# A change to a kernel

A Trainium2 kernel in raw Bass. Each change is traced through the code before it is run; then its result is given, and at the end why.

## The inputs

From the reference program:

~~~python
kernel_name = 'mk_decoder_postln_d1_seqx_r8_7f6edc'
~~~

The reference program's inputs, by name, type and shape:

~~~text
x: float32 [8, 256, 128]
ctx_1024: float32 [8, 512, 128]
L0_attn_W_DKV: float32 [128, 32]
L0_attn_W_UK: float32 [32, 128]
L0_attn_W_UV: float32 [32, 128]
L0_attn_W_UQ: float32 [128, 128]
L0_attn_W_O: float32 [128, 128]
L0_xattn_w_q: float32 [128, 128]
L0_xattn_w_k: float32 [128, 128]
L0_xattn_w_v: float32 [128, 128]
L0_xattn_w_o: float32 [128, 128]
L0_ffn_Wg: float32 [128, 8]
L0_ffn_W1: float32 [8, 128, 256]
L0_ffn_W2: float32 [8, 256, 128]
~~~

## The kernel

This version passes the check below. Parts that the changes do not touch are left out, as marked.

~~~python
from contextlib import ExitStack
import concourse.bass as bass
from concourse import mybir
F32 = mybir.dt.float32
F32R = mybir.dt.float32r
BF16 = mybir.dt.bfloat16
ALU = mybir.AluOpType
ACT = mybir.ActivationFunctionType
AX = mybir.AxisListType
P = 128
B, T, D = 8, 256, 128
TC = 512
H, HD = 16, 8
E, HID = 8, 256
QT = T // P
NT = B * QT
SCALE = float(HD) ** -0.5
LN_EPS = 1e-5
TOPW_EPS = 1e-8
GATE = 17
MASKED = -1e30
KV = 512
VW = 32
ROW_M = 4 * HD
class Phase:
    def __init__(self, n, causal, keys, batches_per_step, ahead, item0, unit0, bank0, step0, batch0):
# ... lines 27 to 31 left out
        self.S = B // batches_per_step
# ... lines 33 to 42 left out
        self.x_before = {}
    def item(self, i, j):
        return i * self.G + (self.item0 + j)
    def units(self, i, j):
        return i * (self.G * self.UN) + (self.unit0 + j * self.UN)
    def banks(self, i, j):
        return i * (self.G * self.MB) + (self.bank0 + j * self.MB)
# ... lines 50 to 64 left out
    def events(self, i, j, hh, main, nxt, prev):
# ... lines 66 to 81 left out
        for after, slot, name in ((2, 3, "ctx_T"), (3, 2, "out_proj"), (4, 3, "x_T")):
# ... lines 83 to 85 left out
        return ev
    def count(self, i, main, nxt, prev):
        return sum(len(self.events(i, j, hh, main, nxt, prev)) for j in range(self.G) for hh in range(4))
    def x_start(self, i):
# ... lines 90 to 92 left out
        return i * full + (self.x_before[1] - full)
    def slots_of_step(self, i, main, nxt, prev):
        x, n = self.x_start(i), 0
        for j in range(self.G):
# ... lines 97 to 102 left out
def run_steps(eng, first, second, step):
    step(first, -1, False, first, None)
    step(first, 0, True, first, None)
    with eng.Fori(1, first.S - 1) as i:
        step(first, i, True, first, first)
    step(first, first.S - 1, True, second, first)
    step(second, 0, True, second, first)
    with eng.Fori(1, second.S - 2) as i:
        step(second, i, True, second, second)
    step(second, second.S - 2, True, second, second)
    step(second, second.S - 1, True, None, second)
    step(second, second.S, False, None, second)
def count_events(first, second, x):
    for ph, other in ((first, None), (second, first)):
        for i in range(-1 if ph is first else 0, ph.S + (ph is second)):
            ph.x_before[i] = x
            nxt = ph if i < ph.S - 1 else second if ph is first else None
            x += ph.count(i, 0 <= i < ph.S, nxt, None if i < 0 else ph if i > 0 else other)
    return x
def run_blocks(eng, block):
    block(0)
    with eng.Fori(1, 4) as tb:
        block(tb)
def wait(eng, sem, value):
    if not isinstance(value, int) or value > 0:
        eng.wait_ge(sem, value)
def decoder_layer(nc, x_tok_d, kvT_d, wdkvT_d, wuk_d, wuv_d, self_wq_d, self_wo_d,
                  cross_wq_d, cross_wk_d, cross_wv_d, cross_wo_d, wg_d, w1_d, w2_d, out_d):
    SELF = Phase(0, True, T, 2, 3, 0, 0, 0, 0, 0)
    items, units, banks = B * 4, B * 4 * SELF.UN, B * 4 * SELF.MB
    CROSS = Phase(1, False, TC, 1, 2, items, units, banks, SELF.S, B)
    XN = count_events(SELF, CROSS, 1)
    ALL_UNITS, ALL_BANKS = units + B * 4 * CROSS.UN, banks + B * 4 * CROSS.MB
    ctx = ExitStack()
    with ctx:
        def sb(name, shape, dt=F32):
            return ctx.enter_context(nc.sbuf_tensor(name, shape, dt))
        def pb(name, shape):
            return ctx.enter_context(nc.psum_tensor(name, shape, F32))
        def sem(name):
            return ctx.enter_context(nc.semaphore(name))
        x_tok = sb("x_tok", [P, NT, D])
        xT = sb("xT", [P, B * T])
# ... lines 146 to 149 left out
        w_gate = sb("w_gate", [P, E])
        w1 = sb("w1", [P, E, HID])
        w2 = sb("w2", [P, E, 2, D])
        ident = sb("ident", [P, P])
# ... lines 154 to 157 left out
        k_stack = sb("k_stack", [P, 8192], F32R)
        q_stack = sb("q_stack", [P, 8192], F32R)
# ... lines 160 to 169 left out
        xn = sb("xn", [P, QT, D])
        stats = sb("stats", [P, 4, 6])
        mv = sb("mv", [P, 4, 2])
        rstd = sb("rstd", [P, 4])
        minus_half = sb("minus_half", [P, 4])
        relu = sb("relu", [P, 2, 2, 512])
        act2 = sb("act2", [P, 2, 2, 512])
        lg_sb = sb("lg_sb", [E, 512])
        lmax = sb("lmax", [P, 4])
        lsub = sb("lsub", [P, 4, E])
        lexp = sb("lexp", [P, 4, E])
        lsum = sb("lsum", [P, 4])
        lrec = sb("lrec", [P, 4])
        gp = sb("gp", [P, 4, 2 * E])
        top = sb("top", [P, 4, E])
        rest = sb("rest", [P, 4, 2 * E])
        comb = sb("comb", [P, 4, E])
        acc = sb("acc", [P, 4, D])
        res = sb("res", [P, 4, D])
        ps_s = pb("ps_s", [P, 2, 1024])
        ps_m = pb("ps_m", [P, 2, 512])
        ps_u = pb("ps_u", [P, 512])
        ps_x = pb("ps_x", [P, 512])
        k_scr = [nc.dram_tensor("k_scr_s", (SELF.S, 4, P, KV), F32).ap(),
                 nc.dram_tensor("k_scr_c", (CROSS.S, 4, P, KV), F32).ap()]
        q_scr = [nc.dram_tensor("q_scr_s", (SELF.S, 4, P, SELF.qcols), F32).ap(),
                 nc.dram_tensor("q_scr_c", (CROSS.S, 4, P, CROSS.qcols), F32).ap()]
# ... lines 197 to 201 left out
        ffn_loaded = sem("ffn_loaded")
# ... lines 203 to 205 left out
        qk_done = sem("qk_done")
        exp_done = sem("exp_done")
        masked = sem("masked")
        max_done = sem("max_done")
        max_read = sem("max_read")
        q_row_zero = sem("q_row_zero")
# ... lines 212 to 214 left out
        u_turned, u_divided = sem("u_turned"), sem("u_divided")
        x_full = sem("x_full")
        x_read = sem("x_read")
# ... lines 218 to 220 left out
        v_spread = sem("v_spread")
        rden_done = sem("rden_done")
        ln_chain = sem("ln_chain")
        mv_ready = sem("mv_ready")
        rstd_chain = sem("rstd_chain")
        x_new = sem("x_new")
        lg_done, lg_read, lt_done, lt_sub, lt_exp = (sem("lg_done"), sem("lg_read"), sem("lt_done"),
                                                     sem("lt_sub"), sem("lt_exp"))
        gate_chain = sem("gate_chain")
        h_done, relu_done, sq_done = sem("h_done"), sem("relu_done"), sem("sq_done")
        y_done, acc_chain = sem("y_done"), sem("acc_chain")
        fin_chain, fin_mv, fin_rstd = sem("fin_chain"), sem("fin_mv"), sem("fin_rstd")
        fin_done = sem("fin_done")
        stored = sem("stored")
        def apart(eng):
            eng.sem_inc(taken, 1)
        W = {SELF: w_self, CROSS: w_cross}
        def k_view(ph, slot_item, hh):
            n = (4 * slot_item + hh) * ph.keys
            return k_stack[:, n:n + ph.keys]
        def q_view(ph, slot_item, hh, q0=0, q1=T):
            n = (4 * slot_item + hh) * T
            return q_stack[:, n + q0:n + q1]
        block = ctx.enter_context(nc.Block())
        @block.sync
        def _(sp):
# ... lines 247 to 249 left out
            sp.dma_start(kvT[:, :], kvT_d[0]).then_inc(kv_loaded, 16)
            def step(ph, i, main, nxt, prev):
                for j, hh, evs in ph.slots_of_step(i, main, nxt, prev):
                    for name, eph, ei, arg, x in evs:
                        if name == "max_T":
                            sp.wait_ge(x_read, x + 1)
                            c = (arg % eph.G) * 4 * T
                            sp.dma_start(q_stack[ROW_M:ROW_M + 1, c:c + 4 * T].bitcast(F32),
                                         mx_row[:, arg % 2, :].bitcast(F32)).then_inc(mx_loaded[arg % 2], 16)
                        if name in ("K", "Q"):
                            sp.wait_ge(x_read, x + 1)
                            apart(sp)
                            scr = (k_scr if name == "K" else q_scr)[eph.n][ei + arg]
                            parts, cols = (k_parts, KV) if name == "K" else (q_parts, eph.qcols)
                            order = "(rep hl) p k -> rep p hl k" if name == "K" else "(hl rep) p k -> rep p hl k"
                            dst = scr.rearrange(order, rep=2)
                            for rep in range(2):
                                sp.dma_start(dst[rep], parts[:, :, 0:cols].bitcast(F32))\
                                  .then_inc(k_spilled if name == "K" else q_spilled, 16)
                        if name == "V" and not (eph is CROSS and isinstance(ei, int) and ei + arg == CROSS.S - 1):
                            sp.wait_ge(x_full, x + 1)
                            apart(sp)
                            sp.dma_start(kvT[:, :], kvT_d[ei + (arg + eph.step0 + 1)]).then_inc(kv_loaded, 16)
                    if nxt and (j, hh) in ph.load_at:
                        slot = ph.load_at.index((j, hh))
                        nph, ni = (ph, i + 1) if nxt is ph else (nxt, 0)
                        if main:
                            sp.wait_ge(qk_done, ph.units(i, (slot + 1) * (ph.G // ph.slots)))
                            apart(sp)
                        elif slot == 0:
                            sp.wait_ge(const_done, 1)
                            sp.wait_ge(q_stack_zero, 1)
                        if slot == 0:
                            sp.wait_ge(k_spilled, (i + (2 + ph.step0)) * 32)
                            sp.wait_ge(q_spilled, (i + (2 + ph.step0)) * 32)
                            apart(sp)
                        for scr, stack, width in ((k_scr, k_stack, nph.keys), (q_scr, q_stack, T)):
                            if nph is SELF:
                                bb, h0 = slot // 2, (slot % 2) * 8
                                cols = 8 * width
                                src = scr[0][ni].rearrange("r (d h) k -> (r d) h k", d=HD)\
                                    [:, h0:h0 + 8, bb * width:(bb + 1) * width]
                            else:
                                cols = 4 * width
                                src = scr[1][ni, :, 32 * slot:32 * slot + 32, :]\
                                    .rearrange("r (d h) k -> r d (h k)", d=HD)
                            sp.dma_start(stack[0:4 * HD, slot * cols:(slot + 1) * cols].bitcast(F32), src)\
                              .then_inc(stack_loaded[nph.n][slot], 16)
# ... lines 298 to 305 left out
        def _(pool):
# ... lines 307 to 324 left out
            def normalise(y, out, tiles, chain, base, done):
                apart(pool)
                pool.tensor_scalar(rstd[:, 0:tiles], mv[:, 0:tiles, 1], LN_EPS, 1.0, ALU.add, ALU.mult)\
                    .then_inc(chain, 1)
                pool.wait_ge(chain, base + 1)
                pool.tensor_tensor(rstd[:, 0:tiles], rstd[:, 0:tiles], minus_half[:, 0:tiles], ALU.pow)\
                    .then_inc(chain, 1)
                pool.wait_ge(chain, base + 2)
                apart(pool)
                for t in range(tiles):
                    pool.tensor_scalar(out[:, t, :], y[:, t, :], mv[:, t, 0:1], rstd[:, t:t + 1],
                                       ALU.subtract, ALU.mult).then_inc(done, 1)
            def step(ph, i, main, nxt, prev):
                for j in range(ph.G):
                    w = ph.item(i, j)
                    if j == 0 and main:
                        pool.wait_ge(x_read, ph.x_start(i))
                        wait(pool, pv_done, w)
                        apart(pool)
                        pool.tensor_scalar(v_aug[:, :, :, 0:HD],
                                           v_new[:, :, :].rearrange("p c (h d) -> p c h d", d=HD),
                                           1.0, 0.0, ALU.mult, ALU.add).then_inc(v_spread, 1)
                        pool.wait_ge(v_spread, i + (ph.step0 + 1))
                    if main and ph.causal:
                        pool.wait_ge(exp_done, ph.units(i, j + 1))
                        apart(pool)
                        pr = probs[:, j % 2, 0:2048].rearrange("p (b q) -> p b q", q=256)[:, :, 0:P]
                        pool.affine_select(out=pr, in_=pr, compare_op=ALU.is_ge, fill=0.0, base=0,
                                           pattern=[[0, 8], [1, P]], channel_multiplier=-1)\
                            .then_inc(masked, 1)
                    if main:
                        pool.wait_ge(qk_done, ph.units(i, j + 1))
                        apart(pool)
                        if ph.causal:
                            pool.wait_ge(masked, w + 1)
                            apart(pool)
                        c = j * 4 * T
                        pool.memset(q_stack[ROW_M:ROW_M + 1, c:c + 4 * T].bitcast(F32), 0.0).then_inc(q_row_zero, 1)
                        pool.wait_ge(q_row_zero, w + 1)
                    last = ph.earlier(i, j, 3, main, prev)
                    if last and last[2] % 4 == 3:
                        bph, bi, bj = last
                        bn = bi * bph.bps + (bph.batch0 + bj // 4)
                        pool.wait_ge(mv_ready, bn + 1)
                        normalise(y_sb, xn, QT, rstd_chain, bn * 2, x_new)
                        pool.wait_ge(x_new, bn * QT + QT)
            run_steps(pool, SELF, CROSS, step)
            def block_(tb):
                for e in range(E):
                    n = tb * (2 * E) + 2 * e
                    for c in range(2):
                        pool.wait_ge(relu_done, n + (c + 1))
                        wait(pool, y_done, tb * E + (e - 1))
                        pool.tensor_tensor(act2[:, e % 2, c, :], relu[:, e % 2, c, :], relu[:, e % 2, c, :],
                                           ALU.mult).then_inc(sq_done, 1)
                pool.wait_ge(fin_mv, tb * 4 + 4)
                wait(pool, stored, tb * 16)
                normalise(acc, res, 4, fin_rstd, tb * 2, fin_done)
            run_blocks(pool, block_)
        @block.scalar
        def _(act):
            def copy(out, in_):
                return nc.scalar.activation(out, in_, ACT.Copy)
            act.dma_start(w_self[:, 0, :], self_wq_d).then_inc(w_loaded, 16)
            act.dma_start(w_self[:, 3, :], self_wo_d).then_inc(w_loaded, 16)
            act.dma_start(x_tok[:, :, :], x_tok_d.rearrange("(t p) d -> p t d", p=P)).then_inc(x_loaded, 16)
            for n, d in enumerate((cross_wq_d, cross_wk_d, cross_wv_d, cross_wo_d)):
                act.dma_start(w_cross[:, n, :], d).then_inc(w_loaded, 16)
            act.dma_start(w_gate[:, :], wg_d).then_inc(ffn_loaded, 16)
            act.dma_start(w1[:, :, :], w1_d).then_inc(ffn_loaded, 16)
            act.dma_start(w2[:, :, :, :], w2_d).then_inc(ffn_loaded, 16)
            act.wait_ge(x_full, 1)
            copy(w_self[:, 1:3, :].rearrange("p a b -> p (a b)"), ps_x[:, 0:2 * D]).then_inc(x_read, 1)
            def step(ph, i, main, nxt, prev):
                for j, hh, evs in ph.slots_of_step(i, main, nxt, prev):
                    w = ph.item(i, j)
                    if main and hh % ph.UH == 0:
                        u = hh // ph.UH
                        act.wait_ge(qk_done, ph.units(i, j) + (u + 1))
                        if hh == 0:
                            wait(act, pv_done, w - 1)
                        if ph.causal:
                            nc.scalar.activation(
                                probs[:, j % 2, u * 1024:u * 1024 + 1024]
                                .rearrange("p (h c) -> p h c", h=2)[:, :, 0:384],
                                ps_s[:, u % 2, :].rearrange("p (h c) -> p h c", h=2)[:, :, 0:384],
                                ACT.Exp, scale=SCALE).then_inc(exp_done, 1)
                        else:
                            nc.scalar.activation(probs[:, j % 2, hh * 1024:hh * 1024 + 1024], ps_s[:, u % 2, :],
                                                 ACT.Exp, scale=SCALE).then_inc(exp_done, 1)
                    if hh == 3 and ph.earlier(i, j, 1, main, prev):
                        act.wait_ge(pv_done, w)
                        wait(act, u_turned, w - 1)
                        copy(u_sb[:, :], ps_u[:, 0:T]).then_inc(u_read, 1)
                    for name, eph, ei, arg, x in evs:
                        if name in ("max_T", "K", "Q", "V", "ctx_T", "x_T"):
                            act.wait_ge(x_full, x + 1)
                        if name == "max_T":
                            copy(mx_row[:, arg % 2, :], ps_x[0:4, 0:T]).then_inc(x_read, 1)
                        if name == "K":
                            wait(act, k_spilled, ei * 32 + 32 * (arg + eph.step0))
                            copy(k_parts[:, 0, :], ps_x[:, 0:KV]).then_inc(k_hi, 1)
                        if name == "Q":
                            wait(act, q_spilled, ei * 32 + 32 * (arg + eph.step0))
                            copy(q_parts[:, 0, 0:eph.qcols], ps_x[:, 0:eph.qcols]).then_inc(q_hi, 1)
                        if name == "V":
                            wait(act, v_spread, ei + (arg + eph.step0))
                            copy(v_new[:, :, :].rearrange("p c n -> p (c n)"), ps_x[:, 0:KV]).then_inc(x_read, 1)
                        if name == "ctx_T":
                            copy(ctxT[:, :], ps_x[:, 0:T]).then_inc(x_read, 1)
                        if name == "x_T":
                            b = ei * eph.bps + arg // 4
                            copy(x_tok[:, bass.ds(b * QT, QT), :], xn[:, :, :])
                            copy(xT[:, bass.ds(b * T, T)], ps_x[:, 0:T]).then_inc(x_read, 1)
            run_steps(act, SELF, CROSS, step)
            def block_(tb):
                act.wait_ge(lg_done, tb + 1)
                wait(act, lt_done, tb)
                copy(lg_sb[:, :], ps_x[0:E, 0:512]).then_inc(lg_read, 1)
                for e in range(E):
                    if e == 1:
                        act.wait_ge(lt_sub, tb + 1)
                        nc.scalar.activation(lexp[:, :, :], lsub[:, :, :], ACT.Exp).then_inc(lt_exp, 1)
                    for c in range(2):
                        n = tb * (2 * E) + (2 * e + c)
                        act.wait_ge(h_done, n + 1)
                        wait(act, sq_done, n - 3)
                        nc.scalar.activation(relu[:, e % 2, c, :], ps_s[:, e % 2, 512 * c:512 * c + 512],
                                             ACT.Relu).then_inc(relu_done, 1)
            run_blocks(act, block_)
        @block.vector
        def _(dve):
            v = nc.vector
            v.memset(q_stack[:, :].bitcast(F32), 0.0).then_inc(q_stack_zero, 1)
            dve.wait_ge(x_loaded, 16)
            def moments(y, tiles, chain, base, done):
                for t in range(tiles):
                    v.bn_stats(stats[:, t, :], y[:, t, :]).then_inc(chain, 1)
                dve.wait_ge(chain, base + tiles)
                apart(dve)
                for t in range(tiles):
                    done(t, v.bn_aggr(mv[:, t, :], stats[:, t, :]))
            def divide(w, item):
                dve.wait_ge(u_turned, w - 1)
                g = item[2] % 4
                u = ps_u[:, T:2 * T].rearrange("p (t h c) -> p t h c", t=QT, c=VW)
                v.reciprocal(rden[:, :, :], u[:, :, :, HD]).then_inc(rden_done, 1)
                dve.wait_ge(rden_done, w - 1)
                o = ctxn[:, :, 32 * g:32 * g + 32].rearrange("p t (h c) -> p t h c", c=HD)
                v.tensor_tensor(o, u[:, :, :, 0:HD], rden[:, :, :, None].broadcast_to([P, QT, 4, HD]),
                                ALU.mult).then_inc(u_divided, 1)
            def step(ph, i, main, nxt, prev):
                for j, hh, evs in ph.slots_of_step(i, main, nxt, prev):
                    w = ph.item(i, j)
                    t_item = ph.later(i, j, 0, main, nxt)
                    if t_item:
                        tph, ti, tj = t_item
                        if tph.causal:
                            dve.wait_ge(max_done, tph.banks(ti, tj) + (hh + 1))
                            v.tensor_reduce(out=mx[:, tj % 2, 0, hh:hh + 1], in_=ps_m[:, hh % 2, 0:P],
                                            axis=AX.X, op=ALU.max)
                            v.tensor_reduce(out=mx[:, tj % 2, 1, hh:hh + 1], in_=ps_m[:, hh % 2, P:3 * P],
                                            axis=AX.X, op=ALU.max).then_inc(max_read, 1)
                        else:
                            dve.wait_ge(max_done, tph.banks(ti, tj) + (2 * hh + 1))
                            v.tensor_reduce(out=mx[:, tj % 2, 0, hh:hh + 1], in_=ps_m[:, 0, :],
                                            axis=AX.X, op=ALU.max).then_inc(max_read, 1)
                    two_ago = ph.earlier(i, j, 2, main, prev)
                    if hh == 0 and two_ago:
                        divide(w, two_ago)
                    if t_item and not tph.causal:
                        dve.wait_ge(max_done, tph.banks(ti, tj) + (2 * hh + 2))
                        v.tensor_reduce(out=mx[:, tj % 2, 1, hh:hh + 1], in_=ps_m[:, 1, :],
                                        axis=AX.X, op=ALU.max).then_inc(max_read, 1)
                    for name, eph, ei, arg, x in evs:
                        if name in ("K", "Q"):
                            dve.wait_ge(k_hi if name == "K" else q_hi, ei + (arg + eph.step0 + 1))
                            parts, cols = (k_parts, KV) if name == "K" else (q_parts, eph.qcols)
                            v.tensor_tensor(parts[:, 1, 0:cols], ps_x[:, 0:cols],
                                            parts[:, 0, 0:cols].bitcast(F32), ALU.subtract).then_inc(x_read, 1)
                        if name == "out_proj":
                            dve.wait_ge(x_full, x + 1)
                            b = ei * eph.bps + arg // 4
                            bn = ei * eph.bps + (eph.batch0 + arg // 4)
                            wait(dve, x_new, bn * QT)
                            v.tensor_tensor(y_sb[:, 0:QT, :],
                                            ps_x[:, 0:T].rearrange("p (t d) -> p t d", t=QT),
                                            x_tok[:, bass.ds(b * QT, QT), :], ALU.add).then_inc(x_read, 1)
                            dve.wait_ge(x_read, x + 1)
                            def done(t, ins):
                                if t == QT - 1:
                                    ins.then_inc(mv_ready, 1)
                            moments(y_sb, QT, ln_chain, bn * QT, done)
            run_steps(dve, SELF, CROSS, step)
            def block_(tb):
                g0 = tb * GATE
                def link(ins, n):
                    ins.then_inc(gate_chain, 1)
                    dve.wait_ge(gate_chain, g0 + n)
                    apart(dve)
                def acc_expert(e):
                    dve.wait_ge(y_done, tb * E + (e + 1))
                    for t in range(4):
                        src = x_tok[:, bass.ds(tb * 4 + t, 1), :].rearrange("p a d -> p (a d)") if e == 0 \
                            else acc[:, t, :]
                        v.scalar_tensor_tensor(acc[:, t, :], ps_m[:, e % 2, t * D:(t + 1) * D],
                                               comb[:, t, e:e + 1], src, op0=ALU.mult, op1=ALU.add)\
                            .then_inc(acc_chain, 1)
                dve.wait_ge(lt_done, tb + 1)
                lt = ps_u[:, 0:4 * E].rearrange("p (t e) -> p t e", t=4)
                link(v.tensor_reduce(out=lmax[:, :], in_=lt, axis=AX.X, op=ALU.max), 1)
                v.tensor_tensor(lsub[:, :, :], lt, lmax[:, :, None].broadcast_to([P, 4, E]),
                                ALU.subtract).then_inc(lt_sub, 1)
                dve.wait_ge(lt_exp, tb + 1)
                link(v.tensor_reduce(out=lsum[:, :], in_=lexp[:, :, :], axis=AX.X, op=ALU.add), 2)
                link(v.reciprocal(lrec[:, :], lsum[:, :]), 3)
                link(v.tensor_tensor(gp[:, :, 0:E], lexp[:, :, :], lrec[:, :, None].broadcast_to([P, 4, E]),
                                     ALU.mult), 4)
                for t in range(4):
                    v.max(out=rest[:, t, 0:E], in_=gp[:, t, 0:E]).then_inc(gate_chain, 1)
                dve.wait_ge(gate_chain, g0 + 8)
                link(v.tensor_copy(top[:, :, 0:2], rest[:, :, 0:2]), 9)
                link(v.scalar_tensor_tensor(lsum[:, :], top[:, :, 0], TOPW_EPS, top[:, :, 1],
                                            op0=ALU.add, op1=ALU.add), 10)
                link(v.reciprocal(lrec[:, :], lsum[:, :]), 11)
                for t in range(4):
                    v.match_replace(out=rest[:, t, :], in_to_replace=top[:, t, :], in_values=gp[:, t, :],
                                    imm_value=0.0).then_inc(gate_chain, 1)
                dve.wait_ge(gate_chain, g0 + 15)
                link(v.tensor_tensor(comb[:, :, :], gp[:, :, 0:E], rest[:, :, 0:E], ALU.subtract), 16)
                link(v.tensor_tensor(comb[:, :, :], comb[:, :, :], lrec[:, :, None].broadcast_to([P, 4, E]),
                                     ALU.mult), 17)
                for e in range(E):
                    if e > 0:
                        dve.wait_ge(acc_chain, tb * (4 * E) + 4 * e)
                    else:
                        wait(dve, fin_done, tb * 4)
                    acc_expert(e)
                dve.wait_ge(acc_chain, tb * (4 * E) + 4 * E)
                def done(t, ins):
                    ins.then_inc(fin_mv, 1)
                moments(acc, 4, fin_chain, tb * 4, done)
            run_blocks(dve, block_)
        @block.tensor
        def _(pe):
            mm = nc.tensor.matmul
            pe.wait_ge(lat_loaded, 48)
            for n in range(2):
                last = mm(ps_x[:, n * D:(n + 1) * D], w_lat[:, 0, :], w_lat[:, 1 + n, :], start=True, stop=True)
            last.then_inc(x_full, 1)
            pe.wait_ge(const_done, 1)
            def step(ph, i, main, nxt, prev):
                for j, hh, evs in ph.slots_of_step(i, main, nxt, prev):
                    w = ph.item(i, j)
                    if main and hh % ph.UH == 0:
                        u = hh // ph.UH
                        if hh == 0:
                            pe.wait_ge(mx_loaded[j % 2], i * (8 * ph.G) + 16 * ((ph.item0 + j) // 2 + 1))
                        wait(pe, exp_done, ph.units(i, j) + (u - 1))
                        for h in range(hh, hh + ph.UH):
                            for c in range(ph.KC):
                                q0 = c * P if ph.causal else 0
                                col = (h - hh) * 512 + c * T
                                last = mm(ps_s[:, u % 2, col:col + T - q0],
                                          k_view(ph, j, h)[:, c * P:(c + 1) * P], q_view(ph, j, h, q0, T),
                                          start=True, stop=True)
                        last.then_inc(qk_done, 1)
                    t_item = ph.later(i, j, 0, main, nxt)
                    if t_item:
# ... lines 594 to 645 left out
                    for name, eph, ei, arg, x in evs:
# ... lines 647 to 669 left out
                        if name == "ctx_T":
                            pe.wait_ge(u_divided, eph.item(ei, arg) + 1)
                            for t in range(QT):
                                last = nc.tensor.transpose(ps_x[:, t * P:(t + 1) * P], ctxn[:, t, :], ident[:, :])
# ... lines 674 to 677 left out
                        if name == "x_T":
                            pe.wait_ge(x_new, ei * (QT * eph.bps) + QT * (eph.batch0 + arg // 4 + 1))
                            for t in range(QT):
                                last = nc.tensor.transpose(ps_x[:, t * P:(t + 1) * P], xn[:, t, :], ident[:, :])
                        last.then_inc(x_full, 1)
            run_steps(pe, SELF, CROSS, step)
            pe.wait_ge(ffn_loaded, 48)
            pe.wait_ge(x_read, XN)
            pe.wait_ge(exp_done, ALL_UNITS)
            pe.wait_ge(max_read, ALL_BANKS)
            def block_(tb):
                toks = xT[:, bass.ds(tb * 512, 512)]
                def second(e):
                    wait(pe, acc_chain, tb * (4 * E) + 4 * (e - 1))
                    pe.wait_ge(sq_done, tb * (2 * E) + (2 * e + 2))
                    for t in range(4):
                        for c in range(2):
                            last = mm(ps_m[:, e % 2, t * D:(t + 1) * D], act2[:, e % 2, c, t * P:(t + 1) * P],
                                      w2[:, e, c, :], start=(c == 0), stop=(c == 1))
                    last.then_inc(y_done, 1)
                wait(pe, lg_read, tb)
                mm(ps_x[0:E, 0:512], w_gate[:, :], toks, start=True, stop=True).then_inc(lg_done, 1)
                for e in range(E):
                    for c in range(2):
                        wait(pe, relu_done, tb * (2 * E) + (2 * e + c - 3))
                        mm(ps_s[:, e % 2, 512 * c:512 * c + 512], w1[:, e, c * P:(c + 1) * P], toks,
                           start=True, stop=True).then_inc(h_done, 1)
                    if e == 0:
                        pe.wait_ge(lg_read, tb + 1)
                        wait(pe, lt_sub, tb)
                        apart(pe)
                        for t in range(4):
                            last = nc.tensor.transpose(ps_u[:, t * E:(t + 1) * E], lg_sb[:, t * P:(t + 1) * P],
                                                       ident[0:E, 0:E])
                        last.then_inc(lt_done, 1)
                    if e > 0:
                        second(e - 1)
                second(E - 1)
            run_blocks(pe, block_)
def kernel(x, ctx_1024, L0_attn_W_DKV, L0_attn_W_UK, L0_attn_W_UV, L0_attn_W_UQ, L0_attn_W_O,
           L0_xattn_w_q, L0_xattn_w_k, L0_xattn_w_v, L0_xattn_w_o, L0_ffn_Wg, L0_ffn_W1, L0_ffn_W2):
    import numpy as np
    import concourse.bacc as bacc
    from concourse.bass_utils import run_bass_kernel_spmd
# ... lines 722 to 744 left out
    args = [nc.dram_tensor(n, v.shape, mybir.dt.from_np(v.dtype), kind="ExternalInput").ap()
            for n, v in arrays.items()]
    out = nc.dram_tensor("out_dram", (B * T, D), F32, kind="ExternalOutput").ap()
# ... lines 748 to 751 left out
~~~

## The check

Each version is built for the chip and then run in the instruction-level simulator with its race detector on. The run must end, and the outputs must be finite and agree with the reference within bounds. A version can fail by a data race, a semaphore race, a deadlock, NaN or inf, wrong values, a read of memory that it has not written, or a refusal by the build. The simulator fills memory that was never written with NaN and refuses most reads of bytes that still belong to an earlier tile.

## Change 1, to the kernel above

~~~diff
--- before.py
+++ after.py
@@ -17,7 +17,9 @@
 SCALE = float(HD) ** -0.5
 LN_EPS = 1e-5
 TOPW_EPS = 1e-8
-GATE = 17
+BT = 4
+BLOCKS = NT // BT
+GATE_TILES = ((0, 12), (12, 16))
 MASKED = -1e30
 KV = 512
 VW = 32
@@ -111,7 +113,6 @@
         step(second, i, True, second, second)
     step(second, second.S - 2, True, second, second)
     step(second, second.S - 1, True, None, second)
-    step(second, second.S, False, None, second)
 def count_events(first, second, x):
     for ph, other in ((first, None), (second, first)):
         for i in range(-1 if ph is first else 0, ph.S + (ph is second)):
@@ -120,9 +121,10 @@
             x += ph.count(i, 0 <= i < ph.S, nxt, None if i < 0 else ph if i > 0 else other)
     return x
 def run_blocks(eng, block):
-    block(0)
-    with eng.Fori(1, 4) as tb:
-        block(tb)
+    block(0, True, False)
+    with eng.Fori(1, BLOCKS) as tb:
+        block(tb, True, True)
+    block(BLOCKS, False, True)
 def wait(eng, sem, value):
     if not isinstance(value, int) or value > 0:
         eng.wait_ge(sem, value)
@@ -173,19 +175,22 @@
         rstd = sb("rstd", [P, 4])
         minus_half = sb("minus_half", [P, 4])
         relu = sb("relu", [P, 2, 2, 512])
-        act2 = sb("act2", [P, 2, 2, 512])
-        lg_sb = sb("lg_sb", [E, 512])
-        lmax = sb("lmax", [P, 4])
-        lsub = sb("lsub", [P, 4, E])
-        lexp = sb("lexp", [P, 4, E])
-        lsum = sb("lsum", [P, 4])
-        lrec = sb("lrec", [P, 4])
-        gp = sb("gp", [P, 4, 2 * E])
-        top = sb("top", [P, 4, E])
-        rest = sb("rest", [P, 4, 2 * E])
-        comb = sb("comb", [P, 4, E])
-        acc = sb("acc", [P, 4, D])
+        sq = sb("sq", [P, 2, 2, 512])
+        lmax = sb("lmax", [P, NT])
+        lsub = sb("lsub", [P, NT, E])
+        lexp = sb("lexp", [P, NT, E])
+        lsum = sb("lsum", [P, NT])
+        lrec = sb("lrec", [P, NT])
+        gp = sb("gp", [P, NT, 2 * E])
+        top = sb("top", [P, NT, E])
+        rest = sb("rest", [P, NT, 2 * E])
+        comb = sb("comb", [P, NT, E])
+        comb_b = sb("comb_b", [P, BT, E])
+        acc = sb("acc", [P, 2, BT, D])
         res = sb("res", [P, 4, D])
+        w1_hi, w1_lo, w2_hi, w2_lo = [k_stack[:, n * 2048:(n + 1) * 2048] for n in range(4)]
+        x_hi, x_lo = q_stack[:, 0:2048], q_stack[:, 2048:4096]
+        s_hi, s_lo = [q_stack[:, n:n + 2048].rearrange("p (e c t) -> p e c t", e=2, c=2) for n in (4096, 6144)]
         ps_s = pb("ps_s", [P, 2, 1024])
         ps_m = pb("ps_m", [P, 2, 512])
         ps_u = pb("ps_u", [P, 512])
@@ -224,11 +229,13 @@
         mv_ready = sem("mv_ready")
         rstd_chain = sem("rstd_chain")
         x_new = sem("x_new")
-        lg_done, lg_read, lt_done, lt_sub, lt_exp = (sem("lg_done"), sem("lg_read"), sem("lt_done"),
-                                                     sem("lt_sub"), sem("lt_exp"))
-        gate_chain = sem("gate_chain")
+        lt_done, lt_sub, lt_exp = sem("lt_done"), sem("lt_sub"), sem("lt_exp")
+        gate_chain, comb_ready = sem("gate_chain"), sem("comb_ready")
+        ffn_hi, ffn_lo1, ffn_lo2 = sem("ffn_hi"), sem("ffn_lo1"), sem("ffn_lo2")
         h_done, relu_done, sq_done = sem("h_done"), sem("relu_done"), sem("sq_done")
+        s_hi_done, s_lo_done = sem("s_hi_done"), sem("s_lo_done")
         y_done, acc_chain = sem("y_done"), sem("acc_chain")
+        comb_copied = sem("comb_copied")
         fin_chain, fin_mv, fin_rstd = sem("fin_chain"), sem("fin_mv"), sem("fin_rstd")
         fin_done = sem("fin_done")
         stored = sem("stored")
@@ -369,17 +376,22 @@
                         normalise(y_sb, xn, QT, rstd_chain, bn * 2, x_new)
                         pool.wait_ge(x_new, bn * QT + QT)
             run_steps(pool, SELF, CROSS, step)
-            def block_(tb):
-                for e in range(E):
+            pool.wait_ge(ffn_hi, 2)
+            pool.tensor_tensor(w2_lo, w2[:, :, :, :].rearrange("p e c d -> p (e c d)"), w2_hi.bitcast(F32),
+                               ALU.subtract).then_inc(ffn_lo2, 1)
+            step(CROSS, CROSS.S, False, None, CROSS)
+            def block_(tb, main, prev):
+                for e in range(E if main else 2):
                     n = tb * (2 * E) + 2 * e
-                    for c in range(2):
+                    for c in range(2 if main else 0):
                         pool.wait_ge(relu_done, n + (c + 1))
-                        wait(pool, y_done, tb * E + (e - 1))
-                        pool.tensor_tensor(act2[:, e % 2, c, :], relu[:, e % 2, c, :], relu[:, e % 2, c, :],
+                        wait(pool, s_lo_done, n + (c - 3))
+                        pool.tensor_tensor(sq[:, e % 2, c, :], relu[:, e % 2, c, :], relu[:, e % 2, c, :],
                                            ALU.mult).then_inc(sq_done, 1)
-                pool.wait_ge(fin_mv, tb * 4 + 4)
-                wait(pool, stored, tb * 16)
-                normalise(acc, res, 4, fin_rstd, tb * 2, fin_done)
+                    if e == 1 and prev:
+                        pool.wait_ge(fin_mv, tb * BT)
+                        wait(pool, stored, tb * 16 - 16)
+                        normalise(acc[:, 1], res, BT, fin_rstd, tb * 2 - 2, fin_done)
             run_blocks(pool, block_)
         @block.scalar
         def _(act):
@@ -437,20 +449,36 @@
                             copy(x_tok[:, bass.ds(b * QT, QT), :], xn[:, :, :])
                             copy(xT[:, bass.ds(b * T, T)], ps_x[:, 0:T]).then_inc(x_read, 1)
             run_steps(act, SELF, CROSS, step)
-            def block_(tb):
-                act.wait_ge(lg_done, tb + 1)
-                wait(act, lt_done, tb)
-                copy(lg_sb[:, :], ps_x[0:E, 0:512]).then_inc(lg_read, 1)
-                for e in range(E):
-                    if e == 1:
-                        act.wait_ge(lt_sub, tb + 1)
-                        nc.scalar.activation(lexp[:, :, :], lsub[:, :, :], ACT.Exp).then_inc(lt_exp, 1)
+            act.wait_ge(qk_done, ALL_UNITS)
+            act.wait_ge(max_done, ALL_BANKS)
+            act.wait_ge(q_row_zero, 2 * items)
+            act.wait_ge(ffn_loaded, 48)
+            copy(w1_hi, w1[:, :, :].rearrange("p e n -> p (e n)")).then_inc(ffn_hi, 1)
+            copy(w2_hi, w2[:, :, :, :].rearrange("p e c d -> p (e c d)")).then_inc(ffn_hi, 1)
+            act.wait_ge(x_read, CROSS.x_before[CROSS.S])
+            copy(x_hi[:, 0:1536], xT[:, 0:1536]).then_inc(ffn_hi, 1)
+            step(CROSS, CROSS.S, False, None, CROSS)
+            act.wait_ge(x_read, XN)
+            copy(x_hi[:, 1536:2048], xT[:, 1536:2048]).then_inc(ffn_hi, 1)
+            def gate_exp(part):
+                t0, t1 = GATE_TILES[part]
+                act.wait_ge(lt_sub, part + 1)
+                nc.scalar.activation(lexp[:, t0:t1, :], lsub[:, t0:t1, :], ACT.Exp).then_inc(lt_exp, 1)
+            def block_(tb, main, prev):
+                for e in range(E if main else 1):
                     for c in range(2):
                         n = tb * (2 * E) + (2 * e + c)
-                        act.wait_ge(h_done, n + 1)
-                        wait(act, sq_done, n - 3)
-                        nc.scalar.activation(relu[:, e % 2, c, :], ps_s[:, e % 2, 512 * c:512 * c + 512],
-                                             ACT.Relu).then_inc(relu_done, 1)
+                        if main:
+                            act.wait_ge(h_done, n + 1)
+                            wait(act, sq_done, n - 3)
+                            nc.scalar.activation(relu[:, e % 2, c, :], ps_s[:, e % 2, 512 * c:512 * c + 512],
+                                                 ACT.Relu).then_inc(relu_done, 1)
+                        if isinstance(tb, int) and main and (e, c) in ((0, 1), (4, 0)):
+                            gate_exp(e // 4)
+                        if main if e > 0 else prev:
+                            act.wait_ge(sq_done, n - 1)
+                            wait(act, y_done, tb * E + (e - 2))
+                            copy(s_hi[:, (e - 1) % 2, c, :], sq[:, (e - 1) % 2, c, :]).then_inc(s_hi_done, 1)
             run_blocks(act, block_)
         @block.vector
         def _(dve):
@@ -516,54 +544,90 @@
                                     ins.then_inc(mv_ready, 1)
                             moments(y_sb, QT, ln_chain, bn * QT, done)
             run_steps(dve, SELF, CROSS, step)
-            def block_(tb):
-                g0 = tb * GATE
-                def link(ins, n):
+            dve.wait_ge(ffn_hi, 1)
+            v.tensor_tensor(w1_lo, w1[:, :, :].rearrange("p e n -> p (e n)"), w1_hi.bitcast(F32),
+                            ALU.subtract).then_inc(ffn_lo1, 1)
+            dve.wait_ge(ffn_hi, 3)
+            v.tensor_tensor(x_lo[:, 0:1536], xT[:, 0:1536], x_hi[:, 0:1536].bitcast(F32),
+                            ALU.subtract).then_inc(ffn_lo1, 1)
+            step(CROSS, CROSS.S, False, None, CROSS)
+            dve.wait_ge(ffn_hi, 4)
+            v.tensor_tensor(x_lo[:, 1536:2048], xT[:, 1536:2048], x_hi[:, 1536:2048].bitcast(F32),
+                            ALU.subtract).then_inc(ffn_lo1, 1)
+            def gate(part, count):
+                t0, t1 = GATE_TILES[part]
+                n = t1 - t0
+                def link(ins, more=0):
+                    nonlocal count
+                    count += 1 + more
                     ins.then_inc(gate_chain, 1)
-                    dve.wait_ge(gate_chain, g0 + n)
+                    dve.wait_ge(gate_chain, count)
                     apart(dve)
-                def acc_expert(e):
-                    dve.wait_ge(y_done, tb * E + (e + 1))
-                    for t in range(4):
-                        src = x_tok[:, bass.ds(tb * 4 + t, 1), :].rearrange("p a d -> p (a d)") if e == 0 \
-                            else acc[:, t, :]
-                        v.scalar_tensor_tensor(acc[:, t, :], ps_m[:, e % 2, t * D:(t + 1) * D],
-                                               comb[:, t, e:e + 1], src, op0=ALU.mult, op1=ALU.add)\
-                            .then_inc(acc_chain, 1)
-                dve.wait_ge(lt_done, tb + 1)
-                lt = ps_u[:, 0:4 * E].rearrange("p (t e) -> p t e", t=4)
-                link(v.tensor_reduce(out=lmax[:, :], in_=lt, axis=AX.X, op=ALU.max), 1)
-                v.tensor_tensor(lsub[:, :, :], lt, lmax[:, :, None].broadcast_to([P, 4, E]),
+                dve.wait_ge(lt_done, part + 1)
+                lt = (ps_m[:, 0, 0:n * E] if part == 0 else ps_u[:, 0:n * E]).rearrange("p (t e) -> p t e", e=E)
+                link(v.tensor_reduce(out=lmax[:, t0:t1], in_=lt, axis=AX.X, op=ALU.max))
+                v.tensor_tensor(lsub[:, t0:t1, :], lt, lmax[:, t0:t1, None].broadcast_to([P, n, E]),
                                 ALU.subtract).then_inc(lt_sub, 1)
-                dve.wait_ge(lt_exp, tb + 1)
-                link(v.tensor_reduce(out=lsum[:, :], in_=lexp[:, :, :], axis=AX.X, op=ALU.add), 2)
-                link(v.reciprocal(lrec[:, :], lsum[:, :]), 3)
-                link(v.tensor_tensor(gp[:, :, 0:E], lexp[:, :, :], lrec[:, :, None].broadcast_to([P, 4, E]),
-                                     ALU.mult), 4)
-                for t in range(4):
+                dve.wait_ge(lt_exp, part + 1)
+                link(v.tensor_reduce(out=lsum[:, t0:t1], in_=lexp[:, t0:t1, :], axis=AX.X, op=ALU.add))
+                link(v.reciprocal(lrec[:, t0:t1], lsum[:, t0:t1]))
+                link(v.tensor_tensor(gp[:, t0:t1, 0:E], lexp[:, t0:t1, :],
+                                     lrec[:, t0:t1, None].broadcast_to([P, n, E]), ALU.mult))
+                for t in range(t0, t1 - 1):
                     v.max(out=rest[:, t, 0:E], in_=gp[:, t, 0:E]).then_inc(gate_chain, 1)
-                dve.wait_ge(gate_chain, g0 + 8)
-                link(v.tensor_copy(top[:, :, 0:2], rest[:, :, 0:2]), 9)
-                link(v.scalar_tensor_tensor(lsum[:, :], top[:, :, 0], TOPW_EPS, top[:, :, 1],
-                                            op0=ALU.add, op1=ALU.add), 10)
-                link(v.reciprocal(lrec[:, :], lsum[:, :]), 11)
-                for t in range(4):
+                link(v.max(out=rest[:, t1 - 1, 0:E], in_=gp[:, t1 - 1, 0:E]), n - 1)
+                link(v.tensor_copy(top[:, t0:t1, 0:2], rest[:, t0:t1, 0:2]))
+                link(v.scalar_tensor_tensor(lsum[:, t0:t1], top[:, t0:t1, 0], TOPW_EPS, top[:, t0:t1, 1],
+                                            op0=ALU.add, op1=ALU.add))
+                v.reciprocal(lrec[:, t0:t1], lsum[:, t0:t1]).then_inc(gate_chain, 1)
+                for t in range(t0, t1 - 1):
                     v.match_replace(out=rest[:, t, :], in_to_replace=top[:, t, :], in_values=gp[:, t, :],
                                     imm_value=0.0).then_inc(gate_chain, 1)
-                dve.wait_ge(gate_chain, g0 + 15)
-                link(v.tensor_tensor(comb[:, :, :], gp[:, :, 0:E], rest[:, :, 0:E], ALU.subtract), 16)
-                link(v.tensor_tensor(comb[:, :, :], comb[:, :, :], lrec[:, :, None].broadcast_to([P, 4, E]),
-                                     ALU.mult), 17)
-                for e in range(E):
-                    if e > 0:
-                        dve.wait_ge(acc_chain, tb * (4 * E) + 4 * e)
-                    else:
-                        wait(dve, fin_done, tb * 4)
-                    acc_expert(e)
-                dve.wait_ge(acc_chain, tb * (4 * E) + 4 * E)
-                def done(t, ins):
-                    ins.then_inc(fin_mv, 1)
-                moments(acc, 4, fin_chain, tb * 4, done)
+                link(v.match_replace(out=rest[:, t1 - 1, :], in_to_replace=top[:, t1 - 1, :],
+                                     in_values=gp[:, t1 - 1, :], imm_value=0.0), n)
+                link(v.tensor_tensor(comb[:, t0:t1, :], gp[:, t0:t1, 0:E], rest[:, t0:t1, 0:E], ALU.subtract))
+                v.tensor_tensor(comb[:, t0:t1, :], comb[:, t0:t1, :],
+                                lrec[:, t0:t1, None].broadcast_to([P, n, E]), ALU.mult).then_inc(comb_ready, 1)
+                return count
+            def block_(tb, main, prev):
+                for e in range(E if main else 2):
+                    if (main if e > 0 else prev) and (main or e == 0):
+                        for c in range(2):
+                            n = tb * (2 * E) + (2 * e + c)
+                            dve.wait_ge(s_hi_done, n - 1)
+                            v.tensor_tensor(s_lo[:, (e - 1) % 2, c, :], sq[:, (e - 1) % 2, c, :],
+                                            s_hi[:, (e - 1) % 2, c, :].bitcast(F32), ALU.subtract)\
+                                .then_inc(s_lo_done, 1)
+                    if main if e > 1 else prev:
+                        ex, a = (e - 2) % E, e % 2
+                        n = tb * E + (e - 2)
+                        if ex == 0:
+                            wait(dve, acc_chain, n * BT)
+                            if isinstance(tb, int) and tb == 0:
+                                dve.wait_ge(comb_ready, 1)
+                            dve_copy = v.tensor_copy(comb_b[:, :, :], comb[:, bass.ds(tb * BT, BT), :])
+                            dve_copy.then_inc(comb_copied, 1)
+                            wait(dve, fin_done, tb * BT)
+                            dve.wait_ge(comb_copied, tb + 1)
+                            apart(dve)
+                        else:
+                            dve.wait_ge(acc_chain, n * BT)
+                            apart(dve)
+                        dve.wait_ge(y_done, n + 1)
+                        for t in range(BT):
+                            src = x_tok[:, bass.ds(tb * BT + t, 1), :].rearrange("p a d -> p (a d)") if ex == 0 \
+                                else acc[:, 1 - a, t, :]
+                            v.scalar_tensor_tensor(acc[:, a, t, :], ps_m[:, a, t * D:(t + 1) * D],
+                                                   comb_b[:, t, ex:ex + 1], src, op0=ALU.mult, op1=ALU.add)\
+                                .then_inc(acc_chain, 1)
+                    if isinstance(tb, int) and main and e == 3:
+                        gate(1, links)
+                    if e == 1 and prev:
+                        dve.wait_ge(acc_chain, tb * (BT * E))
+                        def done(t, ins):
+                            ins.then_inc(fin_mv, 1)
+                        moments(acc[:, 1], BT, fin_chain, tb * BT - BT, done)
+            links = gate(0, 0)
             run_blocks(dve, block_)
         @block.tensor
         def _(pe):
@@ -681,38 +745,54 @@
                                 last = nc.tensor.transpose(ps_x[:, t * P:(t + 1) * P], xn[:, t, :], ident[:, :])
                         last.then_inc(x_full, 1)
             run_steps(pe, SELF, CROSS, step)
+            def logits(part, out):
+                t0, t1 = GATE_TILES[part]
+                for t in range(t0, t1):
+                    last = mm(out[:, (t - t0) * E:(t - t0 + 1) * E], xT[:, t * P:(t + 1) * P], w_gate[:, :],
+                              start=True, stop=True)
+                last.then_inc(lt_done, 1)
             pe.wait_ge(ffn_loaded, 48)
+            pe.wait_ge(x_read, CROSS.x_before[CROSS.S])
+            pe.wait_ge(max_read, ALL_BANKS)
+            logits(0, ps_m[:, 0, :])
+            step(CROSS, CROSS.S, False, None, CROSS)
             pe.wait_ge(x_read, XN)
+            pe.wait_ge(u_divided, 2 * items)
+            logits(1, ps_u[:, :])
             pe.wait_ge(exp_done, ALL_UNITS)
-            pe.wait_ge(max_read, ALL_BANKS)
-            def block_(tb):
-                toks = xT[:, bass.ds(tb * 512, 512)]
-                def second(e):
-                    wait(pe, acc_chain, tb * (4 * E) + 4 * (e - 1))
-                    pe.wait_ge(sq_done, tb * (2 * E) + (2 * e + 2))
-                    for t in range(4):
+            def block_(tb, main, prev):
+                for e in range(E if main else 2):
+                    if main:
                         for c in range(2):
-                            last = mm(ps_m[:, e % 2, t * D:(t + 1) * D], act2[:, e % 2, c, t * P:(t + 1) * P],
-                                      w2[:, e, c, :], start=(c == 0), stop=(c == 1))
-                    last.then_inc(y_done, 1)
-                wait(pe, lg_read, tb)
-                mm(ps_x[0:E, 0:512], w_gate[:, :], toks, start=True, stop=True).then_inc(lg_done, 1)
-                for e in range(E):
-                    for c in range(2):
-                        wait(pe, relu_done, tb * (2 * E) + (2 * e + c - 3))
-                        mm(ps_s[:, e % 2, 512 * c:512 * c + 512], w1[:, e, c * P:(c + 1) * P], toks,
-                           start=True, stop=True).then_inc(h_done, 1)
-                    if e == 0:
-                        pe.wait_ge(lg_read, tb + 1)
-                        wait(pe, lt_sub, tb)
-                        apart(pe)
-                        for t in range(4):
-                            last = nc.tensor.transpose(ps_u[:, t * E:(t + 1) * E], lg_sb[:, t * P:(t + 1) * P],
-                                                       ident[0:E, 0:E])
-                        last.then_inc(lt_done, 1)
-                    if e > 0:
-                        second(e - 1)
-                second(E - 1)
+                            if isinstance(tb, int):
+                                toks_hi, toks_lo = (x[:, tb * 512:tb * 512 + 512] for x in (x_hi, x_lo))
+                                if (tb, e, c) == (0, 0, 0):
+                                    pe.wait_ge(ffn_lo1, 2)
+                            else:
+                                toks_hi, toks_lo = (x[:, bass.ds(tb * 512, 512)] for x in (x_hi, x_lo))
+                            wait(pe, relu_done, tb * (2 * E) + (2 * e + c - 3))
+                            w = slice(e * HID + c * P, e * HID + (c + 1) * P)
+                            h = ps_s[:, e % 2, 512 * c:512 * c + 512]
+                            mm(h, w1_hi[:, w], toks_hi, start=True, stop=False)
+                            mm(h, w1_hi[:, w], toks_lo, start=False, stop=False)
+                            mm(h, w1_lo[:, w], toks_hi, start=False, stop=True).then_inc(h_done, 1)
+                    if main if e > 1 else prev:
+                        ex, a = (e - 2) % E, e % 2
+                        n = tb * E + (e - 2)
+                        if isinstance(tb, int) and (tb, e) == (0, 2):
+                            pe.wait_ge(ffn_lo2, 1)
+                            pe.wait_ge(lt_sub, 1)
+                        wait(pe, acc_chain, n * BT - BT)
+                        pe.wait_ge(s_lo_done, n * 2 + 2)
+                        for t in range(BT):
+                            for c in range(2):
+                                w = slice((ex * 2 + c) * D, (ex * 2 + c + 1) * D)
+                                act_hi, act_lo = (s[:, a, c, t * P:(t + 1) * P] for s in (s_hi, s_lo))
+                                y = ps_m[:, a, t * D:(t + 1) * D]
+                                mm(y, act_hi, w2_hi[:, w], start=(c == 0), stop=False)
+                                mm(y, act_hi, w2_lo[:, w], start=False, stop=False)
+                                last = mm(y, act_lo, w2_hi[:, w], start=False, stop=(c == 1))
+                        last.then_inc(y_done, 1)
             run_blocks(pe, block_)
 def kernel(x, ctx_1024, L0_attn_W_DKV, L0_attn_W_UK, L0_attn_W_UV, L0_attn_W_UQ, L0_attn_W_O,
            L0_xattn_w_q, L0_xattn_w_k, L0_xattn_w_v, L0_xattn_w_o, L0_ffn_Wg, L0_ffn_W1, L0_ffn_W2):
~~~

### Trace

1. Hunks in order.
   - Constants: `BT=4`, `BLOCKS=4`, `GATE_TILES`. `run_steps` loses its last call, and `run_blocks` calls blocks 0..4 with flags.
   - Buffers: `act2` becomes `sq`, `lg_sb` goes, gate tiles grow to NT=16, `comb_b` and a double `acc` appear. The FFN hi/lo operands alias `k_stack` and `q_stack`.
   - Semaphores: `lg_*` go; `ffn_hi`, `ffn_lo1`, `ffn_lo2`, `s_hi_done`, `s_lo_done`, `comb_ready`, `comb_copied` arrive.
   - Pool: `w2_lo`, drain step, `sq`, delayed normalise.
   - Scalar: hi copies, `gate_exp`, relu, `s_hi`.
   - Vector: lo parts, `gate`, `s_lo`, accumulation, moments.
   - Tensor: logits into `ps_m` bank 0 and `ps_u`, three-pass products.

2. Removed drain call. Pool, scalar, vector and tensor each call `step(CROSS, CROSS.S, False, None, CROSS)` themselves. The sync queue does not. Its `step` acts on max_T, K, Q, V and loads under `nxt`. At i=S, `nxt` is None, and the offsets 2, 3, 4 give the drain ctx_T, out_proj and x_T. The sync FFN store lies in lines 298 to 305, left out; how it loops is not visible.

3. Space and shapes. Gate tiles add 144+3072 B, `comb_b` 128, `acc` 2048, and `lg_sb` frees 2048: +3344 B per partition. The full total cannot be formed. Four 2048-column slices fill `k_stack` exactly. `s_hi` and `s_lo` are 2·2·512=2048 columns each, at 4096 and 6144. The pad initialisation of `gp` and `top` is in left-out lines.

4. Are the stacks free when overwritten? Scalar waits `qk_done` ALL_UNITS, `max_done` ALL_BANKS and `q_row_zero` 2*32=64. The pool memset raises `q_row_zero` to w+1, last 64. Stack loads and the mx row precede the products that read them. Vector and pool write lo slices only after `ffn_hi`, which follows those waits. `ffn_loaded` 48 is also before it. Closed.

5. Is xT ready for tiles 0..11? x_T comes four items after a batch's last item. CROSS has four items per step, so batch 6 is turned in step 7 and only batch 7 in step 8. `x_before[CROSS.S]` therefore covers 7 batches, and columns 0:1536 need six. `count_events` sets key S, since its range reaches S for `second`. The rest waits for `XN` on scalar and tensor.

6. Does the early work deadlock? Scalar's `ffn_hi` 1, 2 need pool's step 7 memset and PE's step 7, neither behind `ffn_hi`. `ffn_hi` 3 needs x events of step 7, whose vector reads precede vector's wait for `ffn_hi` 1. Pool's normalise of batch 7 falls at step 8, j=2, after `w2_lo`, and `w2_lo` needs only `ffn_hi` 2. No cycle.

7. `ffn_lo1` rises to 3 but PE waits for 2 only. Is `x_lo[:,1536:2048]` unordered for block 3? At (0,2) PE waits `lt_sub` 1. Vector's subtract for `lt_sub` is issued after the third `ffn_lo1` write, and the Trainium skill's PSUM page calls the vector queue strict FIFO. Its vector page warns that this does not make an unsynchronised immediate read safe. Here the reader waits on a completion increment of a later vector instruction. Between them vector waited on `gate_chain` 1, an instruction behind the write. The order holds; `x_hi`'s last part is carried by vector's `ffn_hi` 4.

8. Gate counts, n=12: 1, 2, 3, 4 for max, sum, reciprocal and `gp`. Then 12 maxes make 16, copy 17, sum 18. Reciprocal plus 12 replaces is 13 increments, and `more=n` adds 13: 31. Subtract is 32. Part 1 (n=4) starts from 32: 36 after `gp`, 40, 41, 42, 47, 48. Each wait equals the number issued. `nonlocal count` binds the parameter.

9. Is `comb[:,12:16]` read without a wait for `comb_ready` 2? Its writer ends gate(1) at tb=0, e=3; the reader is the `comb_b` copy at tb=3. Between them vector waits on `acc_chain` for accumulations issued after gate(1), the first at e=5, and on many later ones. Here the waits on those later accumulations cover gate(1)'s write. Tiles 0:4 have the explicit `comb_ready` 1 wait.

10. PSUM. Logits 0 use `ps_m` bank 0 after `max_read` ALL_BANKS; y for expert 0 enters that bank after `lt_sub` 1, which follows the linked max read. Logits 1 use `ps_u` after `u_divided` 64, the last divide. h enters `ps_s` after `exp_done` ALL_UNITS. Each h is one 512-word bank. In y, the four t groups run one after another, so a later start clearing the bank's bits meets only finished groups.

11. Rings, N=16tb+2e+c.
   - h waits relu N-3; relu waits sq N-3; sq waits `s_lo_done` N-3: each frees index N-4.
   - `s_hi` copies index N-2 and waits `sq_done` N-1. It waits `y_done` 8tb+e-2, which frees expert e-3.
   - `s_lo` waits `s_hi_done` N-1 and inherits that release.
   - y with n=8tb+e-2 waits `s_lo_done` 2n+2 and `acc_chain` 4n-4.
   At tb=1, e=0: n=6, `s_lo_done` 14, `acc_chain` 20. At tb=4: n=30, 31 wait 62, 64 and 116, 120. Scalar's last copies wait `sq_done` 63, 64; vector's `s_lo` waits 63, 64. All are reached.

12. Accumulator. Expert 0 (e=2) writes `acc[:,0]`, expert 1 reads it and writes 1, expert 7 (next e=1) ends in 1, which `moments(acc[:, 1])` and normalise read. `comb_b` is rewritten after `acc_chain` 32tb, so all readers are done. Vector waits `fin_done` 4tb at e=2, before `acc[:,1]` or `mv` is rewritten. Pool supplies it at e=1 after `fin_mv` 4tb; its sq for e=1 needs `s_lo_done` 16tb, vector's e=0 work. Final moments wait 128; base 4tb-4 fits. `stored` 16tb-16 frees `res`.

13. Could `gate_exp(1)` at (4,0) lock? It needs `lt_sub` 2, issued after vector's e=3. That needs `s_hi` of expert 2 (scalar e=3) and y of expert 1 (PE e=3, `s_lo_done` 4). All precede. `gate_exp(0)` needs only gate(0), before the blocks.

14. Operands. Pool touches SBUF only. F32R slices are written directly and read as F32 through bitcast, as `k_parts` is. Flattened indices e*256+c*128 and (2ex+c)*128 match the rearranges. The products hi·hi+hi·lo+lo·hi keep the error small, and the logits stay F32.

15. Forecast: no printed line leads to a failure. The riskiest access is block 3's read of `x_lo[:,1536:2048]` behind a wait for only 2, closed by `pe.wait_ge(lt_sub, 1)`. What remains is the unseen sync tail and pad initialisation. A pass is expected.

Verdict before the run: it passes the check (chance of passing: 83 in 100).

### Result

The version passed the check.

## Why change 1 passed

A near version failed with a data race:

~~~text
RaceCondition: Single-core race (core 0)
READ(xT) without proper synchronization with prior op WRITE(xT) which is Activation instruction #418, but this READ is only synchronized with Activation instructions through #416.
Prior Instruction I-2062 : ACT Activation out=[dt.float32@xT_set+1792:[[2048, 128], [1, 256]]] in=[dt.float32@ps_x_set:[[512, 128], [1, 256]], 0, 1, 0] func=ActivationFunctionType.Copy  update:S[x_read]++1
Current Instruction I-2063 : ACT Activation out=[dt.float32r@q_stack_set+1536:[[8192, 128], [1, 512]]] in=[dt.float32@xT_set+1536:[[2048, 128], [1, 512]], 0, 1, 0] func=ActivationFunctionType.Copy  update:S[ffn_hi]++1
~~~

From that version to this one:

~~~diff
--- before.py
+++ after.py
@@ -456,6 +456,8 @@
             copy(w1_hi, w1[:, :, :].rearrange("p e n -> p (e n)")).then_inc(ffn_hi, 1)
             copy(w2_hi, w2[:, :, :, :].rearrange("p e c d -> p (e c d)")).then_inc(ffn_hi, 1)
+            act.wait_ge(x_read, CROSS.x_before[CROSS.S])
             copy(x_hi[:, 0:1536], xT[:, 0:1536]).then_inc(ffn_hi, 1)
             step(CROSS, CROSS.S, False, None, CROSS)
+            act.wait_ge(x_read, XN)
             copy(x_hi[:, 1536:2048], xT[:, 1536:2048]).then_inc(ffn_hi, 1)
             def gate_exp(part):
@@ -476,5 +478,5 @@
                         if main if e > 0 else prev:
                             act.wait_ge(sq_done, n - 1)
-                            wait(act, y_done, tb * E + (e - 3))
+                            wait(act, y_done, tb * E + (e - 2))
                             copy(s_hi[:, (e - 1) % 2, c, :], sq[:, (e - 1) % 2, c, :]).then_inc(s_hi_done, 1)
             run_blocks(act, block_)
~~~

The place most easily broken is scalar's read of its own output. Inside `step(CROSS, CROSS.S, False, None, CROSS)` the x_T event ends with `copy(xT[:, bass.ds(b * T, T)], ps_x[:, 0:T]).then_inc(x_read, 1)`. The last batch lands in columns 1792 to 2047. The next scalar instruction reads them: `copy(x_hi[:, 1536:2048], xT[:, 1536:2048])`. Both are activations on one queue, so issue order alone stands between write and read.

`act.wait_ge(x_read, XN)` holds the read until that write's increment has arrived. The near version lacks it, and its message names this pair: I-2062 writes `xT_set+1792`, and I-2063 reads 512 columns from `xT_set+1536`, synchronised only through #416 while the write is #418.

The earlier `act.wait_ge(x_read, CROSS.x_before[CROSS.S])` does the same for columns 0:1536. The near version lacked it too, but its message names only the later read, and no run shows that wait missing on its own. The third difference, `y_done` at `e - 2` where the near version had `e - 3`, is also outside the message: the slot that `s_hi` rewrites was last read by the product of expert e-3, whose completion is count 8tb+e-2, so the near version's wait was one short.

The deciding rule is the checker's, from the message: a read needs a wait or an explicit drain covering the write even on the same engine. The Trainium skill's Vector engine page agrees: on trn2, unsynchronised same-engine reads right after a write were measured stale, a ScalarE accumulator output used as the next op's `scale` among them. A plain ScalarE copy pair is not among the cases it lists.

The trace in hindsight. The forecast was right. Step 5 decided the tested place: it found that `x_before[CROSS.S]` covers seven batches where columns 0:1536 need six, and that "The rest waits for `XN` on scalar and tensor". It never said that scalar there waits for its own write, and step 15 ranked `x_lo` as riskiest instead. The recount agrees on 3344 B, gate counts 32 and 48, and the tail waits 62, 64, 116 and 120. Steps 5 and 6 lean on `earlier` and `events`, which are partly left out. Steps 2 and 15 left the sync tail and the pad initialisation open; the pass settles both for the checker. Step 9's missing `comb_ready` 2 wait and step 7's wait for 2 were likewise accepted.

To carry over. When a change adds a copy that reads a buffer the same engine has just written, check for a wait or an explicit drain that covers that last write, since queue order alone does not satisfy the checker.
